# A change to a kernel

A Trainium2 kernel in raw Bass for eight cores. Each change is traced through the code before it is run; then its result is given, and at the end why.

## The inputs

The reference program's inputs, by name, type and shape, before any split over the cores:

~~~text
x: float32 [16, 64, 512]
ctx_4096: float32 [16, 64, 512]
mask_1x1xSxS2_bk0: bool [1, 1, 64, 64]
L0_ffn_weight: float32 [512, 512]
L0_ffn_bias: float32 [512]
L0_ffn_centroids: float32 [64, 512]
L0_ffn_assignments: int32 [512]
L1_xattn_Wq: float32 [512, 4096]
L1_xattn_Wk: float32 [512, 1024]
L1_xattn_Wv: float32 [512, 1024]
L1_xattn_Wo: float32 [4096, 512]
L1_xattn_q_norm_w: float32 [128]
L1_xattn_k_norm_w: float32 [128]
L1_ffn_W: float32 [512, 512]
L1_ffn_b: float32 [512]
L1_ffn_A: float32 [64, 512]
L1_ffn_B: float32 [512, 64]
L1_ffn_gate_w: float32 [4, 512]
L1_ffn_gate_b: float32 [4]
L2_xattn_Wq: float32 [512, 4096]
L2_xattn_Wk: float32 [512, 1024]
L2_xattn_Wv: float32 [512, 1024]
L2_xattn_Wo: float32 [4096, 512]
L2_ffn_W_gate: float32 [1376, 512]
L2_ffn_W_up: float32 [1376, 512]
L2_ffn_W_down: float32 [512, 1376]
L3_ffn_gate_w: int32 [512, 1792]
L3_ffn_gate_z: int32 [4, 1792]
L3_ffn_gate_s: float32 [4, 1792]
L3_ffn_up_w: int32 [512, 1792]
L3_ffn_up_z: int32 [4, 1792]
L3_ffn_up_s: float32 [4, 1792]
L3_ffn_down_w: int32 [1792, 512]
L3_ffn_down_z: int32 [14, 512]
L3_ffn_down_s: float32 [14, 512]
~~~

## The kernel

This version passes the check below. Parts that the changes do not touch are left out, as marked.

~~~python
from contextlib import ExitStack
import numpy as np
import concourse.bass as bass
from concourse import mybir
F32 = mybir.dt.float32
F32R = mybir.dt.float32r
BF16 = mybir.dt.bfloat16
I32 = mybir.dt.int32
U8 = mybir.dt.uint8
ALU = mybir.AluOpType
ACT = mybir.ActivationFunctionType
AX = mybir.AxisListType
P = 128
CORES = 8
B, C, N = 16, 64, 512
D = N
KT = D // P
T = B * C
NT = T // P
BATCHES = P // C
NC = 64
HG, HD, GROUPS = 4, 128, 8
FF = 1376
# ... lines 24 to 30 left out
PIECE = 2 * D
RAW, HIGH = 8, 3
# ... lines 33 to 35 left out
        last = pe.matmul(ps, m.xT[:, k, :], w[:, i * width:(i + 1) * width], start=(k == 0), stop=(k == KT - 1))
    return last
def split_product(pe, ps, x, w, start, stop):
    pe.matmul(ps, x[0], w[0], start=start, stop=False)
    pe.matmul(ps, x[0], w[1], start=False, stop=False)
    return pe.matmul(ps, x[1], w[0], start=False, stop=stop)
# ... lines 42 to 46 left out
        self.beside = lambda eng, g: None
        self.steps_scalar = self.steps_vector = self.steps_tensor = self.steps_gpsimd = lambda eng, *more: {}
        self.scalar_early = self.vector_early = nothing
class Order:
    def __init__(self, eng, sem):
        self.eng, self.sem, self.count = eng, sem, 0
    def link(self, ins):
        ins.then_inc(self.sem, 1)
        self.count += 1
        self.eng.wait_ge(self.sem, self.count)
def run(schedule, parts):
    for step, i in schedule:
        if step in parts:
            parts[step](i)
# ... lines 61 to 65 left out
    for _ in range(3):
# ... lines 67 to 91 left out
class Piece:
    def __init__(self, rows, cols, src, used):
        self.rows, self.cols, self.src, self.used = slice(0, rows), slice(0, cols), src, used
class Stream:
    def __init__(self, m):
        self.raw = [m.sb(f"weights_{i}", [P, PIECE]) for i in range(RAW)]
        self.loaded = [m.sem(f"weights_{i}_loaded") for i in range(RAW)]
        self.hi = [m.sb(f"weights_high_{i}", [P, PIECE], F32R) for i in range(HIGH)]
        self.lo = [m.sb(f"weights_low_{i}", [P, PIECE], F32R) for i in range(HIGH)]
# ... lines 101 to 112 stand in the diff
            if n in self.between:
                self.between[n](sp)
            if n >= RAW:
                sp.wait_ge(*self.order[n - RAW].used)
            sp.dma_start(self.raw[n % RAW][piece.rows, piece.cols], piece.src).then_inc(self.loaded[n % RAW], 16)
    def plain(self, pe, name):
        n = self.at[name]
        pe.wait_ge(self.loaded[n % RAW], 16 * (n // RAW + 1))
        return self.raw[n % RAW]
    def high(self, act, name):
        n, k = self.at[name], self.split_of[name]
        act.wait_ge(self.loaded[n % RAW], 16 * (n // RAW + 1))
        if k >= HIGH:
            act.wait_ge(*self.splits[k - HIGH][1])
        act.activation(self.hi[k % HIGH][:, :], self.raw[n % RAW][:, :], ACT.Copy).then_inc(self.s_high, 1)
    def low(self, ve, name):
# ... lines 129 to 134 stand in the diff
        return self.hi[k % HIGH], self.lo[k % HIGH]
class Memory:
    def __init__(self, nc, ctx, dram):
        self.nc, self.ctx, self.d = nc, ctx, dram
        self.scope = ctx
        self.ctxT_own = self.sb("ctx_turned_own", [P, KT, P])
        self.xn = self.sb("x_normed", [P, D])
        self.xT = self.sb("x_normed_turned", [P, KT, P])
        self.xh, self.xl = (self.sb(f"x_turned_{h}", [P, KT, P], F32R) for h in ("high", "low"))
# ... lines 144 to 147 left out
        self.half, self.tmp = self.sb("rsqrt_half", [P, 8]), self.sb("rsqrt_tmp", [P, 8])
        self.ones_row, self.ones_col = self.sb("ones_row", [1, P]), self.sb("ones_col", [P, 1])
        self.ps = [ctx.enter_context(nc.psum_tensor(f"bank{i}", [P, 512], F32)) for i in range(8)]
        self.s_const, self.s_ident, self.s_ones = self.sem("constants_loaded"), self.sem("ident_loaded"), self.sem("ones_ready")
        self.s_order = self.sem("vector_order")
        self.s_xn, self.s_turned, self.s_xT = self.sem("x_normed"), self.sem("x_turned"), self.sem("xT_ready")
        self.s_xh, self.s_xl = self.sem("x_turned_high"), self.sem("x_turned_low")
        self.s_x, self.s_half = self.sem("x_final"), self.sem("first_half_used")
        self.halves = 0
        self.x_own = self.sb("x_own", [P, D])
        self.stream = Stream(self)
# ... lines 159 to 163 left out
        self.group_sems = {h: self.sem(f"group_{h}") for h in (
            "q", "kv", "projected", "v_copied", "q_ready", "k_ready", "q_turned", "k_turned", "qT_copied", "kT_copied",
            "scores", "exp", "rtotal", "probs_gpsimd", "probs_vector", "probs_turned", "probT_copied", "heads", "heads_copied")}
    def sb(self, name, shape, dt=F32):
        return self.scope.enter_context(self.nc.sbuf_tensor(f"sb_{name}", shape, dt))
    def sem(self, name):
        return self.ctx.enter_context(self.nc.semaphore(name))
def keep_running(m, pe, bank, n):
    for _ in range(n):
# ... lines 173 to 177 left out
        last = pe.transpose(m.ps[bank][:, k * P:(k + 1) * P], m.xn[:, k * P:(k + 1) * P], m.ident[:, :])
    last.then_inc(m.s_turned, 1)
def keep_turned(m, act, layer, bank):
    act.wait_ge(m.s_turned, turned(layer))
    act.activation(m.xT[:, :, :], m.ps[bank][:, :].rearrange("p (k t) -> p k t", k=KT), ACT.Copy).then_inc(m.s_xT, 1)
# ... lines 183 to 185 left out
def context_and_clusters(m, beside, keys):
    ph = Phase()
# ... lines 188 to 228 left out
    s_rows = [m.sem(f"l0_rows_loaded_{u}") for u in range(2)]
    s_own = m.sem("l0_own_rows_loaded")
    s_x2, s_c2 = ([m.sem(f"l0_{h}_loaded_{u}") for u in range(BUFFERS)] for h in ("x", "ctx"))
    s_high, s_low = m.sem("l0_high_parts"), m.sem("l0_low_parts")
    s_iota = m.sem("c0_iota")
    s_xn, s_score, s_nb, s_exp = m.sem("l0_xn"), m.sem("l0_scores"), m.sem("l0_nbias"), m.sem("l0_exp")
    s_turn, s_pT, s_val = m.sem("l0_probT"), [m.sem(f"l0_probT_copied_{u}") for u in range(2)], m.sem("l0_out")
    s_onorm, s_oT = m.sem("l0_out_normed"), m.sem("l0_out_turned")
    s_xn2, s_x2t, s_x2T = m.sem("c0_xn"), m.sem("c0_xn_turned"), m.sem("c0_xT")
    s_sd, s_sdr, s_sdc = m.sem("c0_deviation"), m.sem("c0_deviation_row"), m.sem("c0_deviation_row_copied")
    s_dot, s_shift, s_cexp, s_hits = m.sem("c0_dots"), m.sem("c0_shifted"), m.sem("c0_exp"), m.sem("c0_hits")
    s_cnt, s_miss, s_nmiss, s_flag = m.sem("c0_count"), m.sem("c0_missing_ready"), m.sem("c0_missing_sum"), m.sem("c0_flag")
    s_densec = m.sem("c0_dense_copied")
    s_dense, s_chitb, s_col, s_qsel = m.sem("c0_dense"), m.sem("c0_hit_wide"), m.sem("c0_column"), m.sem("c0_row_hit")
    s_oown, s_order = m.sem("c0_owner_ready"), m.sem("l0_vector_order")
    def stream():
# ... lines 245 to 248 left out
    ph.stream = stream
# ... lines 250 to 257 left out
    def sync(sp):
# ... lines 259 to 269 left out
        sp.dma_start(owner[:, :], m.d["c0_owner"].to_broadcast([NC, D])).then_inc(m.s_const, 16)
        sp.dma_start(m.x_own[:, :], m.d["x"][0:P, :]).then_inc(s_own, 16)
    ph.sync = sync
# ... lines 273 to 286 left out
    first = [("norm", (0, 1)), ("split", 0), ("norm", (1, 1 + BATCHES))]
# ... lines 288 to 300 left out
    def gpsimd(pool):
        def split(i):
            u, w = i % 2, slot(i)
            pool.wait_ge(s_high, 2 * i + 1)
            pool.tensor_tensor(cs[u][second_half, :], c2[w][second_half, :], cs[u][second_half, :].bitcast(F32), ALU.subtract).then_inc(s_low, 1)
            pool.wait_ge(s_low, 2 * i + 1)
            pool.wait_ge(s_high, 2 * i + 2)
            pool.tensor_tensor(xs[1][u][:, :], x2[w][:, :], xs[0][u][:, :].bitcast(F32), ALU.subtract).then_inc(s_low, 1)
# ... lines 309 to 313 left out
    ph.gpsimd = gpsimd
    def scalar(act):
# ... lines 316 to 320 left out
        def split(i):
# ... lines 322 to 325 left out
            act.activation(cs[u][:, :], c2[w][:, :], ACT.Copy).then_inc(s_high, 1)
            act.wait_ge(s_xn, i + 1)
            act.activation(xs[0][u][:, :], x2[w][:, :], ACT.Copy).then_inc(s_high, 1)
        def scores(s):
# ... lines 330 to 333 left out
            at = s - start_of(t)
# ... lines 335 to 368 left out
    ph.scalar = scalar
    def vector(ve, after):
        order = Order(ve, s_order)
# ... lines 372 to 392 left out
        def split(i):
            w = slot(i)
            ve.tensor_scalar(x2[w][:, :], x2[w][:, :], mean_var[:, w, 0:1], rstd[:, w:w + 1], ALU.subtract, ALU.mult).then_inc(s_xn, 1)
        def scores(s):
# ... lines 397 to 427 left out
        def rows(t):
# ... lines 429 to 437 left out
        def dots(t):
# ... lines 439 to 441 left out
            ve.tensor_scalar(hits[min(t, 1)][r, :], tail_ps[r, 0:NC], dmx[r, 0:1], None, ALU.subtract).then_inc(s_shift, 1)
# ... lines 443 to 482 left out
    ph.vector = vector
    def tensor(pe):
        def scores(s):
# ... lines 486 to 582 left out
    ph.tensor = tensor
    return ph
def attention(m, rotary, n, layer, beside, keys=None):
    ph = Phase()
# ... lines 587 to 594 left out
    _, kv_ps, qT_ps, kT_ps, s_ps, pT_ps, o_ps, y_ps = m.ps
    q_ps = [y_ps if g == 1 else m.ps[0] for g in range(G)]
    S = lambda h: m.sem(f"{n}_{h}")
    base = GROUPS if rotary else 0
    A = lambda h: m.group_sems[h]
# ... lines 600 to 603 left out
    s_pt, s_pT, s_o, s_oc = A("probs_turned"), A("probT_copied"), A("heads"), A("heads_copied")
    s_tab = S("tables_loaded")
    if rotary:
# ... lines 607 to 614 left out
        s_th, s_mk, s_rot, s_k0, s_o0 = S("tanh"), S("masked"), S("q_products"), S("k_products"), S("heads_first_batch")
    else:
        sq = m.sb(f"{n}_squares", [P, HG + 2, HD])
        ss, rs = m.sb(f"{n}_mean_square", [P, HG + 2]), m.sb(f"{n}_rms", [P, HG + 2])
        nw, wqk = m.sb(f"{n}_norm_w", [P, 2]), m.sb(f"{n}_norm_w_product", [P, 1])
        kvT = m.sb(f"{n}_kvT", [P, KT, BATCHES, 2, C])
        s_wqk, s_nb, s_sq = S("norm_w_product"), S("nbias"), S("squares")
        s_kvT = S("kvT_ready")
# ... lines 623 to 628 stand in the diff
        schedule += [("q_first", 1), ("turn_q", 0), ("turn_k", 0), ("scores", 0), ("q", 1), ("use_q", 1), ("kv", 1), ("turn_p", 0),
                     ("high_first", 2), ("high_rest", 2), ("low_x", 0), ("low_first", 2), ("heads", 0), ("low_rest", 2)]
    else:
        schedule += [*queries(1), ("turn_q", 0), ("turn_k", 0), ("use_q", 1), ("scores", 0), ("high_first", 2), ("low_x", 0), ("low_first", 2),
                     ("kv", 1), ("turn_p", 0), ("high_rest", 2), ("heads", 0), ("low_rest", 2)]
    for g in range(1, G):
        schedule += [("turn_q", g), ("turn_k", g)]
        schedule += [("q_first", g + 1)] if g + 1 < G else []
        schedule += [("scores", g)]
        schedule += [("q", g + 1), ("use_q", g + 1)] if g + 1 < G else [("project", g - 1)]
        schedule += [("high_first", g + 2), ("low_first", g + 2)] if not rotary else []
        schedule += [("kv", g + 1)] if g + 1 < G else []
# ... lines 641 to 647 stand in the diff
        schedule += [("keys", 0)] if g + 3 == G else []
    schedule += [("keys_values", 0), ("project", G - 1)]
    def pieces(step, g):
        return {"q_first": [f"{n}_wq{g}_0"], "q": [f"{n}_wq{g}_1"], "kv": [] if rotary else [f"{n}_wkv{g}"],
                "project": [f"{n}_wo{g}_0", f"{n}_wo{g}_1"], "project_first": [f"{n}_wo{g}_0"], "project_rest": [f"{n}_wo{g}_1"]}.get(step, [])
    def early_stream(g0, g1):
        for g in range(g0, g1):
            m.stream.add(f"{n}_wkv{g}", P, PIECE, w_d[g][:, 2 * PIECE:3 * PIECE], (s_early, g + 1))
# ... lines 656 to 663 left out
    def early_keep(act, g0, g1, bank):
        act.wait_ge(s_early, g1)
        act.activation(kvs[:, g0:g1, :], m.ps[bank][:, 0:(g1 - g0) * KV].rearrange("p (g c) -> p g c", g=g1 - g0), ACT.Copy).then_inc(s_kept, 1)
    def early_kept(eng, g):
        eng.wait_ge(s_kept, KEPT[g])
    ph.early_stream, ph.early_products, ph.early_keep, ph.early_kept = early_stream, early_products, early_keep, early_kept
    def stream():
        for step, g in schedule:
            first, last = {"q_first": (0, None), "q": (PIECE, s_q), "kv": (2 * PIECE, s_kv), "project": (3 * PIECE, s_wo),
                           "project_first": (3 * PIECE, None), "project_rest": (4 * PIECE, s_wo)}.get(step, (0, None))
# ... lines 674 to 680 stand in the diff
    ph.schedule = schedule
    def sync(sp):
        if rotary:
            sp.dma_start(cosk[:, :], m.d["cosk"]).then_inc(s_tab, 16)
            sp.dma_start(sink[:, :], m.d["sink"]).then_inc(s_tab, 16)
            for b in range(BATCHES):
                sp.dma_start(mask_in[b * C:(b + 1) * C, :], m.d["mask"]).then_inc(s_tab, 16)
        else:
            sp.dma_start(nw[:, :], m.d[f"{n}_norm_w"]).then_inc(s_tab, 16)
    ph.sync = sync
    def scalar_first(act):
        act.wait_ge(m.s_const, 64)
# ... lines 693 to 698 stand in the diff
        def use_q(g):
            if rotary:
                pool.wait_ge(s_rot, g + 1)
                if g:
                    pool.wait_ge(s_qt, base + g)
                pool.tensor_tensor(qn[:, :, :], qa[:, :, :], qb[:, :, :], ALU.add).then_inc(s_qn, 1)
        def scores(g):
# ... lines 706 to 712 stand in the diff
            act.wait_ge(m.s_xT, turned(layer))
            for b in range(BATCHES):
                act.activation(kvT[:, :, b, 1, :], m.xT[:, :, b * C:(b + 1) * C], ACT.Copy).then_inc(s_kvT, 1)
        def highs(steps, g):
            for step in steps:
                if splits(step, g):
                    m.stream.high(act, *pieces(step, g))
        def use_q(g):
            if rotary:
                if g == 0:
                    act.wait_ge(m.s_xT, turned(layer))
                    act.activation(m.xh[:, :, :], m.xT[:, :, :], ACT.Copy).then_inc(m.s_xh, 1)
            else:
# ... lines 726 to 728 left out
                act.activation(sq[:, 0:HG, :], q_ps[g][:, :].rearrange("p (h d) -> p h d", h=HG), ACT.Square).then_inc(s_sq, 1)
                if g == 0:
                    act.activation(m.xh[:, :, :], m.xT[:, :, :], ACT.Copy).then_inc(m.s_xh, 1)
                    act.wait_ge(s_kvT, 2 * BATCHES)
                    act.activation(kvh[:, :, :, :, :], kvT[:, :, :, :, :], ACT.Copy).then_inc(m.s_xh, 1)
        def kv(g):
            if not rotary:
                act.wait_ge(s_kv, base + g + 1)
                src = kv_ps[:, :].rearrange("p (b w) -> p b w", b=2)
                act.activation(sq[:, HG:HG + 2, :], src[:, :, 0:HD], ACT.Square).then_inc(s_sq, 1)
                act.activation(v[:, g % 2, :, :], src[:, :, HD:KV], ACT.Copy).then_inc(s_v, 1)
        def turn_q(g):
# ... lines 741 to 743 left out
            act.activation(qT[:, :, :, :].rearrange("p b h r -> p h b r"), qT_ps[:, :].rearrange("p (h b r) -> p h b r", h=HG, b=BATCHES),
                           ACT.Copy).then_inc(s_qT, 1)
        def turn_k(g):
            act.wait_ge(s_kt, base + g + 1)
            if rotary:
                act.activation(kT[:, 0, :], kT_ps[:, 0:P], ACT.Copy).then_inc(s_kT, 1)
            else:
                act.wait_ge(s_wqk, 1)
                act.activation(kT[:, :, :], kT_ps[:, 0:2 * P].rearrange("p (b t) -> p b t", b=2), ACT.Copy, scale=wqk[:, 0:1]).then_inc(s_kT, 1)
        def scores(g):
# ... lines 754 to 762 left out
                for j in range(4):
                    last = act.activation(prob[:, j, :], s_ps[:, j * KEYS:(j + 1) * KEYS], ACT.Exp, bias=nb[:, j:j + 1], accum_out=tot[:, j:j + 1])
                last.then_inc(s_e, 1)
        def high_first(g):
# ... lines 767 to 779 stand in the diff
        keep_turned(m, act, layer + 1, 0)
    ph.scalar = scalar
    def vector_early(ve, order):
        ve.wait_ge(s_tab, 64)
        order.link(ve.tensor_copy(mask[:, :], mask_in[:, :]))
        order.link(ve.tensor_reduce(anyk[:, :], mask[:, :], AX.X, ALU.max))
        order.link(ve.tensor_scalar(none[:, :], anyk[:, :], -1.0, 1.0, ALU.mult, ALU.add))
        order.link(ve.tensor_scalar(mask[:, :], mask[:, :], none[:, 0:1], -1.0, ALU.max, ALU.add))
# ... lines 788 to 790 left out
    ph.vector_early = vector_early
    def vector(ve, order):
# ... lines 793 to 800 left out
        half = HD // 2
        low, high = slice(0, half), slice(half, HD)
        def use_q(g):
            if rotary:
                src = q_ps[g][:, :].rearrange("p (h d) -> p h d", h=HG)
# ... lines 806 to 811 left out
                ve.tensor_tensor(qb[:, :, high], src[:, :, low], wide(sinq, high), ALU.mult).then_inc(s_rot, 1)
        def kv(g):
            if rotary:
# ... lines 815 to 820 left out
                ve.tensor_tensor(kb[:, high], k[:, low], sink[:, high], ALU.mult).then_inc(s_k0, 1)
                ve.wait_ge(s_k0, g + 1)
                ve.tensor_tensor(kn[:, 0, :], ka[:, :], kb[:, :], ALU.add).then_inc(s_kn, 1)
            else:
# ... lines 825 to 831 left out
                ve.tensor_tensor(qn[:, :, :], q_ps[g][:, :].rearrange("p (h d) -> p h d", h=HG),
                                 rs[:, 0:HG].unsqueeze(2).broadcast_to([P, HG, HD]), ALU.mult).then_inc(s_qn, 1)
                ve.wait_ge(s_v, base + g + 1)
                ve.tensor_tensor(kn[:, :, :], kv_ps[:, :].rearrange("p (b w) -> p b w", b=2)[:, :, 0:HD],
                                 rs[:, HG:w].unsqueeze(2).broadcast_to([P, 2, HD]), ALU.mult).then_inc(s_kn, 1)
        def scores(g):
# ... lines 838 to 840 left out
            if rotary:
                ve.wait_ge(s_th, g + 1)
                ve.tensor_tensor(prob[:, :, :], prob[:, :, :], mask[:, :].unsqueeze(1).broadcast_to([P, 4, KEYS]), ALU.add).then_inc(s_mk, 1)
# ... lines 844 to 850 left out
            ve.reciprocal(rt[:, :], tot[:, :]).then_inc(s_rt, 1)
            ve.wait_ge(s_rt, base + g + 1)
            over_total(ve, slice(0, 2)).then_inc(s_pv, 1)
        def heads(g):
            ve.wait_ge(s_o, base + g + 1)
# ... lines 856 to 862 stand in the diff
                    m.stream.low(ve, *pieces(step, g))
        def low_x(_):
            ve.wait_ge(m.s_xh, 3 if rotary else 1)
            ve.tensor_tensor(m.xl[:, :, :], m.xT[:, :, :], m.xh[:, :, :].bitcast(F32), ALU.subtract).then_inc(m.s_xl, 1)
            if not rotary:
                ve.wait_ge(m.s_xh, 2)
                ve.tensor_tensor(kvl[:, :, :, :, :], kvT[:, :, :, :, :], kvh[:, :, :, :, :].bitcast(F32), ALU.subtract).then_inc(m.s_xl, 1)
        def low_first(g):
# ... lines 871 to 873 left out
        run(ph.schedule, dict(use_q=use_q, kv=kv, scores=scores, heads=heads, low_x=low_x, low_first=low_first, low_rest=low_rest,
                              **beside.steps_vector(ve, order)))
# ... lines 876 to 879 left out
    ph.vector = vector
    def tensor(pe):
        def queries_of(g, ks):
            if splits("q", g):
                hi, lo = m.stream.parts(pe, f"{n}_wq{g}_{ks[0] // 2}")
# ... lines 885 to 898 left out
        def kv(g):
# ... lines 900 to 904 left out
            else:
                pe.wait_ge(s_kvT, 2 * BATCHES)
            if splits("kv", g):
                hi, lo = m.stream.parts(pe, f"{n}_wkv{g}")
                pe.wait_ge(m.s_xl, 2)
                for b in range(BATCHES):
                    for k in range(KT):
                        rows = [z[:, k, b, :, :].rearrange("p s r -> p (s r)") for z in (kvh, kvl)]
# ... lines 913 to 917 left out
            for b in range(BATCHES):
                for k in range(KT):
                    rows = kvT[:, k, b, :, :].rearrange("p s r -> p (s r)")
                    last = pe.matmul(kv_ps[:, b * KV:(b + 1) * KV], rows, w[:, k * KV:(k + 1) * KV], start=(k == 0), stop=(k == KT - 1))
            last.then_inc(s_kv, 1)
        def turn_q(g):
# ... lines 924 to 929 left out
        def turn_k(g):
# ... lines 931 to 936 left out
        def scores(g):
# ... lines 938 to 941 left out
            for b in range(BATCHES):
                for hp in range(2):
                    at = hp * 2 + b if rotary else b * 2 + hp
# ... lines 945 to 947 left out
        def turn_p(g):
# ... lines 949 to 952 left out
            for j in range(2 if rotary else 4):
                src = prob[:, 2 * j:2 * j + 2, :].rearrange("p b k -> p (b k)") if rotary else prob[:, j, :]
                last = pe.transpose(pT_ps[:, j * P:(j + 1) * P], src, m.ident[:, :])
            last.then_inc(s_pt, 1)
        def heads(g):
# ... lines 958 to 962 left out
            if g:
                pe.wait_ge(s_oc, base + g)
            for b in range(BATCHES):
                r = slice(b * C, (b + 1) * C)
                lhs, rhs = (kvs[r, g, HD:KV], pT[r, 0:256]) if rotary else (v[:, g % 2, b, :], pT[:, b * 256:(b + 1) * 256])
                if rotary and b:
                    pe.wait_ge(s_o0, g + 1)
                last = pe.matmul(o_ps[:, b * 256:(b + 1) * 256], lhs, rhs, start=True, stop=True)
                if rotary and b == 0:
# ... lines 972 to 977 stand in the diff
                last = pe.matmul(y_ps[:, :], o[:, h, :, :].rearrange("p b r -> p (b r)"), w[:, c],
                                 start=(g == 0 and h == 0), stop=(g == G - 1 and h == HG - 1))
            return last
        def project_first(g):
            pe.wait_ge(s_oc, base + g + 1)
# ... lines 983 to 985 left out
        def project(g):
            project_first(g)
            project_rest(g)
        run(ph.schedule, dict(q_first=q_first, q=q, kv=kv, turn_q=turn_q, turn_k=turn_k, scores=scores, turn_p=turn_p, heads=heads,
                               project=project, project_first=project_first, project_rest=project_rest, **beside.steps_tensor(pe)))
# ... lines 991 to 993 left out
    ph.tensor = tensor
    return ph
def ranked_linear(m, after):
    ph = Phase()
    ag, bb, gb = m.sb("r1_a_gate", [P, KT, RG]), m.sb("r1_b", [MR + 1, D]), m.sb("r1_gate_b", [P, 4])
    sc, eq, cum, ex = (m.sb(f"r1_{n}", [P, 4]) for n in ("scores", "is_best", "taken", "exp"))
    best, nbest, total, top, weight = (m.sb(f"r1_{n}", [P, 1]) for n in ("best", "nbest", "total", "top", "weight"))
    ranked, rT = m.sb("r1_ranked", [P, MR]), m.sb("r1_rankedT", [MR + 1, P])
    hg_ps, y_ps, rT_ps = m.ps[1], m.ps[2], m.ps[3]
    S = lambda h: m.sem(f"r1_{h}")
    s_small, s_init, s_hg, s_nb, s_ex, s_rk, s_rT, s_rc, s_y, s_w = (S(h) for h in (
        "small_loaded", "init", "hg", "nbest", "exp", "ranked", "rankedT", "rankedT_copied", "y", "w_used"))
    def stream():
# ... lines 1007 to 1009 left out
    ph.stream = stream
# ... lines 1011 to 1014 left out
    ph.sync = sync
    def scalar(act):
# ... lines 1017 to 1019 left out
        act.activation(rT[0:MR, :], rT_ps[0:MR, 0:P], ACT.Copy).then_inc(s_rc, 1)
        after.early_keep(act, 7, GROUPS, 1)
        keep_turned(m, act, 4, 5)
    ph.scalar = scalar
# ... lines 1024 to 1047 left out
    ph.vector = vector
    def tensor(pe):
# ... lines 1050 to 1063 left out
        pe.matmul(y_ps[:, :], rT[:, :], bb[:, :], start=False, stop=True).then_inc(s_y, 1)
        after.early_products(pe, 7, GROUPS, 1)
        turn_tokens(m, pe, 4, 5)
    ph.tensor = tensor
    return ph
def gated_feedforward(m, beside):
    ph = Phase()
    chunks = [(c, min(512, FF - c)) for c in range(0, FF, 512)]
    blocks = [(i, min(P, FF - i)) for i in range(0, FF, P)]
    PER = 512 // P
    sil = [m.sb(f"f2_silu_{u}", [P, 512]) for u in range(2)]
    hid = m.sb("f2_hidden", [P, FF])
    hT = m.sb("f2_hiddenT", [P, len(blocks), P])
    g_ps, u_ps, hT_ps, y_ps = m.ps[1:3], m.ps[3:5], m.ps[5:7], m.ps[7]
    S = lambda h: m.sem(f"f2_{h}")
    s_g, s_u, s_sil, s_hid, s_ht, s_hT, s_y = (S(h) for h in ("gate", "up", "silu", "hidden", "hidden_turned", "hiddenT_copied", "y"))
    s_scales = S("row_scales")
    pairs = lambda c: [blocks[b:min(b + 2, c * PER + PER)] for b in range(c * PER, min(len(blocks), (c + 1) * PER), 2)]
    schedule = [("gate", 0), ("up", 0), ("gate", 1), ("up", 1), ("turn", 0), ("gate", 2), ("up", 2), ("turn", 1), ("down", 0), ("down", 1), ("turn", 2), ("down", 2)]
    def pieces(step, c):
        return [f"f2_{step}{c}_{h}" for h in range(2 if step in ("gate", "up") else len(pairs(c)))] if step != "turn" else []
    def stream():
        for step, c in schedule:
            names = pieces(step, c)
            for h, name in enumerate(names):
                ends = {"gate": s_g, "up": s_u, "down": s_y}[step]
                used = (ends, c + 1) if h + 1 == len(names) else next_half(m)
# ... lines 1091 to 1098 left out
                else:
                    at, width = chunks[c]
                    first = KT * at + h * KT // 2 * width
                    m.stream.add(name, P, KT // 2 * width, m.d[f"f2_{step}"][:, first:first + KT // 2 * width], used)
    ph.stream = stream
    def turned_blocks(c):
        mine = blocks[c * PER:(c + 1) * PER]
        full = sum(rows == P for _, rows in mine)
        first = c * PER
        out = [(hT[:, first:first + full, :], hT_ps[c % 2][:, 0:full * P].rearrange("p (b t) -> p b t", t=P))]
        if full < len(mine):
            rows = mine[-1][1]
            out += [(hT[0:rows, first + full, :], hT_ps[c % 2][0:rows, full * P:(full + 1) * P])]
        return out
    def scalar(act):
        def gate(c):
            w = chunks[c][1]
            act.wait_ge(s_g, c + 1)
            if c >= 2:
                act.wait_ge(s_hid, c - 1)
            if c == 0:
                act.wait_ge(s_scales, 1)
            act.activation(sil[c % 2][:, 0:w], g_ps[c % 2][:, 0:w], ACT.Silu, scale=m.rstd[:, 0:1]).then_inc(s_sil, 1)
# ... lines 1122 to 1126 left out
        run(schedule, dict(gate=gate, turn=turn))
    ph.scalar = scalar
    def vector(ve, order):
        row_scales(m, ve, order)
        ve.sem_inc(s_scales, 1)
        def up(c):
            at, w = chunks[c]
            ve.wait_ge(s_sil, c + 1)
            ve.wait_ge(s_u, c + 1)
            ve.scalar_tensor_tensor(hid[:, at:at + w], u_ps[c % 2][:, 0:w], m.rstd[:, 0:1], sil[c % 2][:, 0:w], ALU.mult, ALU.mult).then_inc(s_hid, 1)
        def down(c):
            beside.beside(ve, c)
        run(schedule, dict(up=up, down=down))
# ... lines 1140 to 1142 left out
    ph.vector = vector
    def tensor(pe):
        pe.wait_ge(m.s_xT, turned(5))
        def project(c, name, ps, done):
            w = chunks[c][1]
            if c >= 2:
                pe.wait_ge(s_hid, c - 1)
# ... lines 1150 to 1152 left out
        def gate(c):
            project(c, "f2_gate", g_ps, s_g)
        def up(c):
            project(c, "f2_up", u_ps, s_u)
        def turn(c):
            pe.wait_ge(s_hid, c + 1)
# ... lines 1159 to 1163 left out
        def down(c):
            pe.wait_ge(s_hT, c + 1)
            for h, pair in enumerate(pairs(c)):
                w = m.stream.plain(pe, f"f2_down{c}_{h}")
                for at, (_, rows) in enumerate(pair):
                    b = c * PER + 2 * h + at
                    cols = slice(at * D, (at + 1) * D)
                    last = pe.matmul(y_ps[:, :], hT[0:rows, b, :], w[0:rows, cols], start=(b == 0), stop=(b == len(blocks) - 1))
                last.then_inc(*((s_y, 1) if h + 1 == len(pairs(c)) else (m.s_half, 1)))
        run(schedule, dict(gate=gate, up=up, turn=turn, down=down))
    ph.tensor = tensor
    return ph
def linear_attention(m, beside):
    ph = Phase()
    ek, ekT = m.sb("n3_k_exp", [P, D]), m.sb("n3_kT", [P, KT, P])
    HEADS = P // 8
# ... lines 1180 to 1183 left out
    ctx = m.sb("n3_ctx", [P, D])
    kT_ps, kv_ps, y_ps, yT_ps = m.ps[1], m.ps[5], m.ps[2], m.ps[3:5]
    S = lambda h: m.sem(f"n3_{h}")
    s_in, s_nb, s_ek, s_kt, s_kT, s_kv, s_kvm, s_eq, s_yT, s_yn, s_y = (S(h) for h in (
        "loaded", "nbias", "k_exp", "k_turned", "kT_copied", "kv", "kv_masked", "q_exp", "yT", "y_over_den", "y"))
    def load(sp):
        sp.dma_start(blocks[:, :], m.d["blocks"]).then_inc(s_in, 16)
        sp.dma_start(ctx[:, :], m.d["ctx"]).then_inc(s_in, 16)
    ph.load = load
    def steps_scalar(act):
        def keys_exp(_):
            act.wait_ge(s_nb, 1)
            act.activation(ek[:, :], ctx[:, :], ACT.Exp, bias=nb[:, 0:1], accum_out=tot[:, :]).then_inc(s_ek, 1)
        def keys_turn(_):
            act.wait_ge(s_kt, 1)
            act.activation(ekT[:, :, :], kT_ps[:, :].rearrange("p (k c) -> p k c", k=KT), ACT.Copy).then_inc(s_kT, 1)
        return dict(keys_exp=keys_exp, keys_turn=keys_turn)
    ph.steps_scalar = steps_scalar
# ... lines 1202 to 1206 left out
        return dict(keys=keys)
    ph.steps_vector = steps_vector
# ... lines 1209 to 1214 left out
    ph.vector_masked = vector_masked
    def steps_tensor(pe):
# ... lines 1217 to 1226 left out
        return dict(keys_turn=keys_turn, keys_values=keys_values)
    ph.steps_tensor = steps_tensor
# ... lines 1229 to 1231 left out
    ph.scalar = scalar
    def vector(ve, order):
        beside.vector_early(ve)
        for h in range(2):
            ks = slice(2 * h, 2 * h + 2)
            src = yT_ps[h][:, 0:2 * (P + HEADS)].rearrange("p (k n) -> p k n", k=2)
# ... lines 1238 to 1246 left out
    ph.vector = vector
# ... lines 1248 to 1262 left out
    ph.tensor = tensor
    return ph
def quantised_feedforward(m):
    ph = Phase()
    PARTS = 3
# ... lines 1268 to 1284 left out
    DEEP = 3
    LAG = 4
    sil = m.sb("f3_silu", [P, 2, P])
    hid, hrem = (m.sb(f"f3_{h}", [P, DEEP, P]) for h in ("hidden", "hidden_rest"))
    hp = [m.sb(f"f3_hidden_part_{i}", [P, DEEP, P], BF16) for i in range(PARTS)]
    scaled = [a.rearrange("p b h r -> p (b h) r").rearrange("p (g x) r -> p g (x r)", g=KT) for a in (m.qT,)] + [m.pT[:, :].rearrange("p (g t) -> p g t", g=KT)]
    g_ps, u_ps, d_ps = m.ps[0:2], m.ps[2:4], m.ps[5:7]
    misc_ps = m.ps[7]
    S = lambda h: m.sem(f"f3_{h}")
# ... lines 1294 to 1301 stand in the diff
        pool.dma_start(zz[:, :, :].rearrange("r j n -> r (j n)"), m.d["f3_zero_rows"]).then_inc(s_zz, 16)
    ph.load_zeros = load_zeros
    def load(sp):
        for dst, src in ((sgu[:, :, :, :], m.d["f3_scales"].rearrange("p (j t g) -> p j t g", j=2, t=QT)),
                         (sd[:, :, :], m.d["f3_down_scales"].rearrange("p (k g) -> p k g", k=KT)),
# ... lines 1307 to 1310 left out
            sp.dma_start(dst, src).then_inc(s_small, 16)
    ph.load = load
    def load_weights(pool, i):
        pool.dma_start(w[:, 2 * i:2 * i + 2, :], m.d["f3_w"][2 * i:2 * i + 2].rearrange("t p n -> p t n")).then_inc(s_w[i // 2], 16)
    ph.load_weights = load_weights
    schedule = []
    for t in range(QT + 3):
# ... lines 1318 to 1320 left out
        schedule += [("down", t - 3)] if t >= 3 else []
    def gpsimd(pool):
        def gate_up(t):
            u = t % 2
            pool.wait_ge(s_us, t + 1)
            pool.tensor_tensor(scaled[u][:, 0:2, :], scaled[u][:, 0:2, :], scaled[u][:, 2:4, :], ALU.add).then_inc(s_add, 1)
            pool.wait_ge(s_add, 2 * t + 1)
# ... lines 1328 to 1339 stand in the diff
        act.wait_ge(m.s_turned, turned(7))
        src = m.ps[0][:, :].rearrange("p (k t) -> p k t", k=KT)
        act.activation(xT[:, :, :], src, ACT.Copy).then_inc(m.s_xT, 1)
        act.activation(xp[0][:, :, :], src, ACT.Copy).then_inc(s_parts, 1)
        act.wait_ge(s_rem, 1)
        act.activation(xp[1][:, :, :], rem[:, :, :], ACT.Copy).then_inc(s_parts, 1)
        def gate_up(t):
            u = t % 2
            act.wait_ge(s_u, t + 1)
            if t >= 2:
                act.wait_ge(s_hid, t - 1)
            for g in range(KT):
                last = act.activation(scaled[u][:, g, :], u_ps[u][:, g * P:(g + 1) * P], ACT.Copy, scale=sgu[:, 1, t, g:g + 1])
            last.then_inc(s_us, 1)
            act.wait_ge(s_acc, KT * (t + 1))
            act.activation(sil[:, u, :], acc[:, u, :], ACT.Silu).then_inc(s_sil, 1)
        def hidden(t):
            w = t % DEEP
# ... lines 1358 to 1368 stand in the diff
    ph.scalar = scalar
    def scale_zeros(ve):
        ve.wait_ge(s_small, 128)
        ve.scalar_tensor_tensor(szd[:, :], szd_z[:, :], -1.0, szd[:, :], ALU.mult, ALU.mult).then_inc(s_sz, 1)
        ve.tensor_copy(in_tile_b[:, :, :], in_tile[:, :, :]).then_inc(s_sz, 1)
    ph.scale_zeros = scale_zeros
    def vector(ve, order):
        ve.wait_ge(s_parts, 1)
        ve.wait_ge(m.s_xT, turned(7))
        ve.tensor_tensor(rem[:, :, :], xT[:, :, :], xp[0][:, :, :], ALU.subtract).then_inc(s_rem, 1)
        ve.wait_ge(s_parts, 2)
        ve.wait_ge(s_rem, 1)
        ve.tensor_tensor(xp[2][:, :, :], rem[:, :, :], xp[1][:, :, :], ALU.subtract).then_inc(s_rem, 1)
        sums = misc_ps[0:ROWS, 0:P]
        ve.wait_ge(s_xs, 1)
        for i in range(2):
            ve.tensor_copy(xs_part[i][:, :], sums if i == 0 else xs_rest[0][:, :]).then_inc(s_xsp, 1)
            ve.wait_ge(s_xsp, i + 1)
            ve.scalar_tensor_tensor(xs_rest[i][:, :], xs_part[i][:, :], minus_above[:, i:i + 1], sums if i == 0 else xs_rest[0][:, :],
                                    ALU.mult, ALU.add).then_inc(s_xsr, 1)
# ... lines 1389 to 1391 left out
        def gate_up(t):
            u, w = t % 2, t % DEEP
            ve.wait_ge(s_g, t + 1)
# ... lines 1395 to 1398 left out
            for g in range(KT):
                part, scale = g_ps[u][:, g * P:(g + 1) * P], sgu[:, 0, t, g:g + 1]
                if g == 0:
                    gate = ve.tensor_scalar(a, part, scale, None, ALU.mult)
                else:
                    gate = ve.scalar_tensor_tensor(a, part, scale, a, ALU.mult, ALU.add)
                gate.then_inc(s_acc, 1)
                if before >= 0:
                    add_down(before, g)
                if g + 1 < KT:
                    ve.wait_ge(s_acc, KT * t + g + 1)
        def hidden(t):
            u, w = t % 2, t % DEEP
# ... lines 1412 to 1418 stand in the diff
            scale = sd[:, k, t:t + 1]
            if t == 0:
                ins = ve.tensor_scalar(a, ps, scale, None, ALU.mult)
            else:
                if k == 0:
                    ve.wait_ge(s_dacc, t)
                ins = ve.scalar_tensor_tensor(a, ps, scale, a, ALU.mult, ALU.add)
# ... lines 1426 to 1432 left out
        run(schedule, dict(gate_up=gate_up, hidden=hidden, down=down))
        ve.wait_ge(s_y, 1)
        ve.tensor_tensor(m.x_own[:, :], m.x_own[:, :], m.ps[1][:, :], ALU.add).then_inc(m.s_x, 1)
    ph.vector = vector
    def tensor(pe):
# ... lines 1438 to 1447 left out
        def gate_up(t):
# ... lines 1449 to 1453 left out
            for j, (ps, done, taken) in enumerate(((g_ps, s_g, s_acc), (u_ps, s_u, s_us))):
# ... lines 1455 to 1457 left out
                for g in range(KT):
                    c = (j * KT + g) * P
                    for i in range(PARTS):
                        last = pe.matmul(ps[u][:, g * P:(g + 1) * P], w[:, t, c:c + P], xp[i][:, g, :], start=False, stop=(g == KT - 1 and i == PARTS - 1))
# ... lines 1462 to 1468 stand in the diff
                last = pe.matmul(misc_ps[0:QT, P:2 * P], in_tile_b[:, t, :], hp[i][:, u, :], start=(t == 0 and i == 0), stop=(t == QT - 1 and i == PARTS - 1))
            last.then_inc(s_hs, 1)
            if t >= 2:
                pe.wait_ge(s_dacc, t - 1)
            for k in range(KT):
                c = 2 * D + k * P
# ... lines 1475 to 1477 left out
        run(schedule, dict(gate_up=gate_up, down=down))
        pe.wait_ge(s_hsc, 1)
        pe.wait_ge(s_acc, KT * QT)
# ... lines 1481 to 1485 left out
    ph.tensor = tensor
    return ph
def build(nc, dram, out):
    with ExitStack() as ctx:
        m = Memory(nc, ctx, dram)
        m.f3_w = m.sb("f3_w", [P, QT, 3 * D], BF16)
        s_stored = m.sem("stored")
        beside, beside_first, beside_latent, beside_gated, beside_linear = (Phase() for _ in range(5))
# ... lines 1494 to 1499 stand in the diff
            layer.stream()
        beside_first.scalar_early = latent.scalar_first
        def beside_gpsimd(pool, g):
            if g < QT // 2:
                quantised.load_weights(pool, g)
        beside_latent.beside, beside_latent.vector_early = beside_gpsimd, rotary.vector_early
# ... lines 1506 to 1508 left out
        beside.beside = clear_late
        def load_late(sp):
            sp.wait_ge(m.group_sems["q"], GROUPS + 1)
# ... lines 1512 to 1514 left out
        beside.steps_scalar, beside.steps_vector, beside.steps_tensor = linear.steps_scalar, linear.steps_vector, linear.steps_tensor
        beside.vector_last = linear.vector_masked
        beside_gated.beside = lambda ve, c: quantised.scale_zeros(ve) if c == 0 else None
# ... lines 1518 to 1520 left out
        def _(sp):
# ... lines 1522 to 1528 left out
        def _(act):
# ... lines 1530 to 1532 left out
        def _(ve):
# ... lines 1534 to 1539 left out
        def _(pool):
# ... lines 1541 to 1543 left out
        def _(pe):
# ... lines 1545 to 1547 left out
def lay_out(v):
# ... lines 1549 to 1569 left out
    gate, up, down = a["L2_ffn_W_gate"].T, a["L2_ffn_W_up"].T, a["L2_ffn_W_down"].T
# ... lines 1571 to 1588 left out
    x, ctx = (a[s].reshape(NT, P, D) for s in ("x", "ctx_4096"))
# ... lines 1590 to 1592 left out
    for core in range(CORES):
# ... lines 1594 to 1609 left out
~~~

## The check

Each version is built for the chip and then run in the instruction-level simulator with its race detector on. The run must end, and the outputs must be finite and agree with the reference within bounds. A version can fail by a data race, a semaphore race, a deadlock, NaN or inf, wrong values, a read of memory that it has not written, or a refusal by the build. The simulator fills memory that was never written with NaN and refuses most reads of bytes that still belong to an earlier tile.

## Change 1, to the kernel above

~~~diff
--- before.py
+++ after.py
@@ -101,12 +101,20 @@
         self.s_high, self.s_low = m.sem("weights_high"), m.sem("weights_low")
         self.order, self.at, self.between = [], {}, {}
         self.splits, self.split_of = [], {}
-    def add(self, name, rows, cols, src, used, split=False):
+        self.s_out_high, self.s_out_low = m.sem("weights_out_high"), m.sem("weights_out_low")
+        self.out_splits, self.out_of = [], {}
+    def out_rings(self, m):
+        self.out_lo, self.out_hi = ([m.sb(f"weights_out_{h}_{i}", [P, PIECE], F32R) for i in range(2)] for h in ("low", "high"))
+    def add(self, name, rows, cols, src, used, split=False, out=False):
         self.at[name] = len(self.order)
         if split:
             self.split_of[name] = len(self.splits)
             self.splits.append((name, used))
             used = (self.s_low, len(self.splits))
+        if out:
+            self.out_of[name] = len(self.out_splits)
+            self.out_splits.append((name, used))
+            used = (self.s_out_low, len(self.out_splits))
         self.order.append(Piece(rows, cols, src, used))
     def load(self, sp):
         for n, piece in enumerate(self.order):
@@ -129,6 +137,20 @@
         n, k = self.at[name], self.split_of[name]
         ve.wait_ge(self.s_high, k + 1)
         ve.tensor_tensor(self.lo[k % HIGH][:, :], self.raw[n % RAW][:, :], self.hi[k % HIGH][:, :].bitcast(F32), ALU.subtract).then_inc(self.s_low, 1)
+    def out_high(self, act, name):
+        n, k = self.at[name], self.out_of[name]
+        act.wait_ge(self.loaded[n % RAW], 16 * (n // RAW + 1))
+        if k >= 2:
+            act.wait_ge(*self.out_splits[k - 2][1])
+        act.activation(self.out_hi[k % 2][:, :], self.raw[n % RAW][:, :], ACT.Copy).then_inc(self.s_out_high, 1)
+    def out_low(self, pool, name):
+        n, k = self.at[name], self.out_of[name]
+        pool.wait_ge(self.s_out_high, k + 1)
+        pool.tensor_tensor(self.out_lo[k % 2][:, :], self.raw[n % RAW][:, :], self.out_hi[k % 2][:, :].bitcast(F32), ALU.subtract).then_inc(self.s_out_low, 1)
+    def out_parts(self, pe, name):
+        k = self.out_of[name]
+        pe.wait_ge(self.s_out_low, k + 1)
+        return self.out_hi[k % 2], self.out_lo[k % 2]
     def parts(self, pe, name):
         k = self.split_of[name]
         pe.wait_ge(self.s_low, k + 1)
@@ -623,6 +645,7 @@
         kvh, kvl = (m.sb(f"{n}_kvT_{h}", [P, KT, BATCHES, 2, C], F32R) for h in ("high", "low"))
     w_d = m.d[f"{n}_w"]
     splits = lambda step, g: g < GROUPS and g >= NATIVE and step in (("q_first", "q") if rotary else ("q_first", "q", "kv"))
+    out_split = lambda g: rotary and 1 <= g < GROUPS - 1
     queries = lambda g: [("q_first", g), ("q", g)]
     schedule = [("kv", 0), *queries(0), ("use_q", 0)] if rotary else [*queries(0), ("use_q", 0), ("kv", 0)]
     if rotary:
@@ -641,7 +664,7 @@
         schedule += [("keys_turn", 0)] if g + 1 == G else []
         schedule += [("project_first", g - 1)] if rotary and g + 1 < G else []
         schedule += [("turn_p", g)]
-        schedule += [("high_first", g + 2), ("high_rest", g + 2), ("low_first", g + 2)] if rotary else [("high_rest", g + 2)]
+        schedule += [("high_first", g + 2), ("high_rest", g + 2), ("out_splits", g), ("low_first", g + 2)] if rotary else [("high_rest", g + 2)]
         schedule += [("keys_exp", 0)] if g + 2 == G else []
         schedule += [("project_rest" if rotary else "project", g - 1)] if g + 1 < G else []
         schedule += [("heads", g), ("low_rest", g + 2)]
@@ -674,7 +697,8 @@
             names = pieces(step, g)
             for h, name in enumerate(names):
                 used = (last, base + g + 1) if last and h + 1 == len(names) else next_half(m)
-                m.stream.add(name, P, PIECE, w_d[g][:, first + h * PIECE:first + (h + 1) * PIECE], used, split=splits(step, g))
+                m.stream.add(name, P, PIECE, w_d[g][:, first + h * PIECE:first + (h + 1) * PIECE], used, split=splits(step, g),
+                             out=out_split(g) and step.startswith("project"))
         if keys:
             keys.early_stream(5, 7)
     ph.stream = stream
@@ -693,6 +717,11 @@
         for b in range(BATCHES):
             act.activation(kvT[:, :, b, 0, :], m.ctxT_own[:, :, b * C:(b + 1) * C], ACT.Copy).then_inc(s_kvT, 1)
     ph.scalar_first = scalar_first
+    def allocate_out():
+        nonlocal oh, ol
+        oh, ol = (m.sb(f"{n}_heads_{h}", [P, HG, BATCHES, C], F32R) for h in ("high", "low"))
+    oh = ol = None
+    ph.allocate_out = allocate_out
     def over_total(eng, j):
         return eng.tensor_tensor(prob[:, j, :], prob[:, j, :], rt[:, j].unsqueeze(2).broadcast_to([P, 2, KEYS]), ALU.mult)
     def gpsimd(pool):
@@ -706,7 +735,11 @@
             pool.wait_ge(s_rt, base + g + 1)
             over_total(pool, slice(2, 4)).then_inc(s_pn, 1)
             beside.beside(pool, g)
-        run(ph.schedule, dict(use_q=use_q, scores=scores, **beside.steps_gpsimd(pool)))
+        def out_lows(g):
+            if out_split(g):
+                for half in range(2):
+                    m.stream.out_low(pool, f"{n}_wo{g}_{half}")
+        run(ph.schedule, dict(use_q=use_q, scores=scores, out_splits=out_lows, **beside.steps_gpsimd(pool)))
     ph.gpsimd = gpsimd
     def scalar(act):
         if not rotary:
@@ -767,13 +800,17 @@
             highs(("q_first",), g)
         def high_rest(g):
             highs(("q", "kv"), g)
+        def out_highs(g):
+            if out_split(g):
+                for half in range(2):
+                    m.stream.out_high(act, f"{n}_wo{g}_{half}")
         def turn_p(g):
             cols = 4 * KEYS
             act.wait_ge(s_pt, base + g + 1)
             if g:
                 act.wait_ge(s_o, base + g)
             act.activation(pT[:, 0:cols], pT_ps[:, 0:cols], ACT.Copy).then_inc(s_pT, 1)
-        run(ph.schedule, dict(use_q=use_q, kv=kv, turn_q=turn_q, turn_k=turn_k, scores=scores, turn_p=turn_p, high_first=high_first, high_rest=high_rest,
+        run(ph.schedule, dict(use_q=use_q, kv=kv, turn_q=turn_q, turn_k=turn_k, scores=scores, turn_p=turn_p, high_first=high_first, high_rest=high_rest, out_splits=out_highs,
                                **beside.steps_scalar(act)))
         if keys:
             keys.early_keep(act, 5, 7, 4)
@@ -856,7 +893,12 @@
             if g:
                 ve.wait_ge(s_wo, base + g)
             src = o_ps[:, :].rearrange("p (b h r) -> p b h r", b=BATCHES, h=HG)
-            ve.tensor_copy(o[:, :, :, :].rearrange("p h b r -> p b h r"), src).then_inc(s_oc, 1)
+            by_batch = lambda t: t[:, :, :, :].rearrange("p h b r -> p b h r")
+            if out_split(g):
+                order.link(ve.tensor_copy(by_batch(oh), src))
+                ve.tensor_tensor(by_batch(ol), src, by_batch(oh).bitcast(F32), ALU.subtract).then_inc(s_oc, 1)
+            else:
+                ve.tensor_copy(by_batch(o), src).then_inc(s_oc, 1)
         def lows(steps, g):
             for step in steps:
                 if splits(step, g):
@@ -972,6 +1014,12 @@
                     last.then_inc(s_o0, 1)
             last.then_inc(s_o, 1)
         def two_heads(g, half):
+            if out_split(g):
+                hi, lo = m.stream.out_parts(pe, f"{n}_wo{g}_{half}")
+                for h in (2 * half, 2 * half + 1):
+                    c = slice(h % 2 * D, (h % 2 + 1) * D)
+                    last = split_product(pe, y_ps[:, :], [z[:, h, :, :].rearrange("p b r -> p (b r)") for z in (oh, ol)], (hi[:, c], lo[:, c]), False, False)
+                return last
             w = m.stream.plain(pe, f"{n}_wo{g}_{half}")
             for h in (2 * half, 2 * half + 1):
                 c = slice(h % 2 * D, (h % 2 + 1) * D)
@@ -1294,8 +1342,9 @@
     s_w = [S(f"w_loaded_{i}") for i in range((QT + 3) // 4)]
     s_small, s_sz, s_zz = S("small_loaded"), S("scale_zero_ready"), S("zero_rows_loaded")
     s_parts, s_rem, s_xs, s_xsp, s_xsr = S("x_parts"), S("x_rest"), S("x_sums"), S("x_sums_part"), S("x_sums_rest")
-    s_g, s_u, s_acc, s_sil, s_hid, s_hp0, s_hp1, s_hp2, s_hrem = (S(h) for h in (
-        "gate", "up", "scaled", "silu", "hidden", "hidden_part_0", "hidden_part_1", "hidden_part_2", "hidden_rest"))
+    s_g, s_u, s_acc, s_sil, s_hid, s_hpa, s_hpp = (S(h) for h in (
+        "gate", "up", "scaled", "silu", "hidden", "hidden_parts_scalar", "hidden_parts_gpsimd"))
+    first_done, second_done = (lambda t: 2 * t + 1), (lambda t: 2 * t + 2)
     s_us, s_add = S("up_scaled"), S("up_added")
     s_d, s_dacc, s_hs, s_hsc, s_y = (S(h) for h in ("down", "down_scaled", "hidden_sums", "hidden_sums_copied", "y"))
     def load_zeros(pool):
@@ -1328,12 +1377,12 @@
             pool.tensor_tensor(scaled[u][:, 0, :], scaled[u][:, 0, :], scaled[u][:, 1, :], ALU.add).then_inc(s_add, 1)
         def hidden(t):
             w = t % DEEP
-            pool.wait_ge(s_hp0, t + 1)
-            pool.tensor_tensor(hrem[:, w, :], hid[:, w, :], hp[0][:, w, :], ALU.subtract).then_inc(s_hrem, 1)
+            pool.wait_ge(s_hpa, first_done(t))
+            pool.tensor_tensor(hrem[:, w, :], hid[:, w, :], hp[0][:, w, :], ALU.subtract).then_inc(s_hpp, 1)
         def last_parts(t):
             w = t % DEEP
-            pool.wait_ge(s_hp1, t + 1)
-            pool.tensor_tensor(hp[2][:, w, :], hrem[:, w, :], hp[1][:, w, :], ALU.subtract).then_inc(s_hp2, 1)
+            pool.wait_ge(s_hpa, second_done(t))
+            pool.tensor_tensor(hp[2][:, w, :], hrem[:, w, :], hp[1][:, w, :], ALU.subtract).then_inc(s_hpp, 1)
         run(schedule, dict(gate_up=gate_up, hidden=hidden, last_parts=last_parts))
     ph.gpsimd = gpsimd
     def scalar(act):
@@ -1358,11 +1407,11 @@
             act.wait_ge(s_hid, t + 1)
             if t >= DEEP:
                 act.wait_ge(s_d, t - DEEP + 1)
-            act.activation(hp[0][:, w, :], hid[:, w, :], ACT.Copy).then_inc(s_hp0, 1)
+            act.activation(hp[0][:, w, :], hid[:, w, :], ACT.Copy).then_inc(s_hpa, 1)
         def last_parts(t):
             w = t % DEEP
-            act.wait_ge(s_hrem, t + 1)
-            act.activation(hp[1][:, w, :], hrem[:, w, :], ACT.Copy).then_inc(s_hp1, 1)
+            act.wait_ge(s_hpp, first_done(t))
+            act.activation(hp[1][:, w, :], hrem[:, w, :], ACT.Copy).then_inc(s_hpa, 1)
         run(schedule, dict(gate_up=gate_up, hidden=hidden, last_parts=last_parts))
         act.wait_ge(s_hs, QT)
         act.activation(hs[:, :], misc_ps[0:QT, P:2 * P], ACT.Copy).then_inc(s_hsc, 1)
@@ -1412,7 +1461,7 @@
             ve.wait_ge(s_sil, t + 1)
             ve.wait_ge(s_add, 2 * t + 2)
             if t >= DEEP:
-                ve.wait_ge(s_hrem, t - DEEP + 1)
+                ve.wait_ge(s_hpp, first_done(t - DEEP))
             ve.tensor_tensor(hid[:, w, :], sil[:, u, :], scaled[u][:, 0, :], ALU.mult).then_inc(s_hid, 1)
         def add_down(t, k):
             a, ps = out_acc[:, k, :], d_ps[t % 2][:, k * P:(k + 1) * P]
@@ -1462,7 +1511,7 @@
                 last.then_inc(done, 1)
         def down(t):
             u = t % DEEP
-            pe.wait_ge(s_hp2, t + 1)
+            pe.wait_ge(s_hpp, second_done(t))
             if t == 0:
                 pe.wait_ge(s_sz, 2)
             for i in range(PARTS):
@@ -1494,6 +1543,10 @@
         rotary = attention(m, True, "a2", 4, beside)
         with ExitStack() as m.scope:
             first, latent, ranked = context_and_clusters(m, beside_first, rotary), attention(m, False, "a1", 2, beside_latent, rotary), ranked_linear(m, rotary)
+        m.scope = ctx
+        with ExitStack() as m.scope:
+            m.stream.out_rings(m)
+            rotary.allocate_out()
         m.scope = ctx
         gated, linear, quantised = gated_feedforward(m, beside_gated), linear_attention(m, beside_linear), quantised_feedforward(m)
         for layer in (first, latent, ranked, rotary, gated):
~~~

### Trace

1. The diff, hunk by hunk.
 - `Stream.__init__`/`add`: new semaphores `s_out_high`, `s_out_low`; `out_rings` makes four `[P, PIECE]` F32R tiles; an `out` piece is released by `s_out_low`.
 - `out_high`/`out_low`/`out_parts`: act rounds raw to `out_hi`, pool subtracts into `out_lo`, PE waits.
 - `out_split`: rotary groups 1 to 6. The schedule gets `("out_splits", g)`; the stream passes `out=`.
 - `allocate_out`: `oh`, `ol`, `[P, HG, BATCHES, C]` F32R.
 - pool, act, vector and PE in rotary use these.
 - quantised: `s_hp0`, `s_hp1`, `s_hp2`, `s_hrem` become `s_hpa`, `s_hpp` with counts 2t+1 and 2t+2.
 - `build`: a second temporary scope holds the rings and `oh`/`ol`.

2. Semaphore count. Added: two in the stream. In quantised, four become two. The net is zero, so the limit on semaphores is no tighter than before.

3. The merged semaphores. `s_hpa` is raised only by act, in `hidden(t)` and `last_parts(t)`; `s_hpp` only by pool in the same steps. Is 2t+1 the hidden part of t? With the order hidden 0, last_parts 0, hidden 1, last_parts 1 the counts are 1, 2, 3, 4 and fit. With hidden 1 ahead of last_parts 0, `second_done(0)` = 2 would be met by hidden 1. The lines building that schedule are left out, so this stays open and is given no weight. Under the first order, PE's wait for 2t+2 on `s_hpp` covers `hp[2]`, and through pool's wait on `s_hpa` also `hp[1]` and `hp[0]`.

4. The stream ring. Piece n reuses the buffer of n-8. In the middle of rotary an iteration streams `q_first`, `q`, and two `wo` pieces, four in all. So `wo{g}_1` waits for `wo{g-2}_1`, which is released by `s_out_low` at iteration g-2, or by plain use for group 0. Act needs `wo{g}` at `out_splits(g)`, by which time that release has been issued. Could the wait on the ring slot close a cycle? `out_high` with k = 2(g-1)+1 waits for the use of `wo{g-1}_1`, signalled by `project_rest(g-1)` on PE. That follows `turn_p(g)` on PE, and needs `heads(g-1)` and `out_low` of g-1, all earlier. Act has already issued its `high_rest(g+2)`. No cycle appears.

5. The raw buffer is released when pool has finished `out_low`. Pool waits `s_out_high >= k + 1`, so act's read of raw is done too. The out ring's two slots are protected by `act.wait_ge(*self.out_splits[k - 2][1])`: PE's use of k-2 is over, and PE itself waited for pool's `s_out_low`. That closes the reuse within the ring.

6. Arithmetic and operands. `oh` is written by `order.link(ve.tensor_copy(...))`, which makes vector wait before it reads `oh` for `ol`; `src` in PSUM is the one PSUM tensor input there. Pool touches only SBUF. `two_heads` passes `start=False, stop=False`; group 0 starts the sum with a plain product and group 7 ends it, since neither satisfies `1 <= g < GROUPS - 1`. `oh = ol = None` stands in `attention`, so `nonlocal` has its binding, and `allocate_out` runs before the engine bodies are traced. These close.

7. Where do the new tiles lie? The new scope opens after the first/latent/ranked scope has closed and closes before `gated, linear, quantised` are allocated. Both therefore start at the same free base, taking allocation to be in order from the freed top. Relative bytes per partition:
 - `out_lo[0]`, `out_lo[1]`: 0 to 8192; `out_hi[0]`: 8192 to 12288; `out_hi[1]`: 12288 to 16384.
 - `oh`: 4·2·64·4 = 2048 bytes, 16384 to 18432; `ol`: 18432 to 20480.
 - `f2_silu` twice 2048: 0 to 4096; `f2_hidden` 1376·4 = 5504: to 9600; `f2_hiddenT` 11·128·4 = 5632: to 15232.
 - `n3_k_exp` (`ek`) 2048: 15232 to 17280; `n3_kT` (`ekT`): 17280 to 19328; further linear tiles follow.
 
 Gated's tiles cover `out_lo` and most of `out_hi`, and are used after rotary. Linear's tiles are the question: `ek` shares 15232 to 16384 with `out_hi[1]` (columns 736 to 1023) and 16384 to 17280 with `oh`. `ekT` shares 17280 to 18432 with `oh` and 18432 to 19328 with `ol`.

8. Is linear idle during rotary? No: `beside.steps_scalar, beside.steps_vector, beside.steps_tensor = linear.steps_scalar, ...`, and the rotary schedule holds `("keys_exp", 0)] if g + 2 == G`. With eight groups that is g = 6, placed right after `("out_splits", 6)` and `low_first`. The line setting G is left out; the uses with `GROUPS` (base, `early_keep(act, 7, GROUPS, 1)`) fit eight.
 
 Act at g = 6:
 - `out_high` for half 1, k = 2·5+1 = 11, writes `out_hi[1]` and raises `s_out_high` to 12.
 - `keys_exp` waits `s_nb >= 1` (vector's keys step of g = 5) and writes `ek` through `act.activation(ek[:, :], ctx[:, :], ACT.Exp, ...)`.
 
 Pool reads `out_hi[1]` in `out_low` after `s_out_high >= 12`, and PE reads it in `project_rest` of group 6, issued at iteration 7 after `scores(7)`. Does `keys_exp` wait for either? Its only wait is `s_nb`. Nothing orders its write against pool's read of the shared bytes. In addition, `oh` is written by vector in `heads(6)`, whose source needs `turn_p(6)`; the bytes 16384 to 17280 of `oh` and `ek` have no order between vector and act's exp either.
 
 The engines run in parallel and are kept apart only by semaphores, as the Trainium skill's architecture overview states. So this is an unordered pair, and PE would also receive exponentials in place of weights.

9. Other linear tiles. From 19328 to 20480, still inside `ol`, lie the tiles that follow `ekT`, in lines left out. `load_late` waits only `m.group_sems["q"] >= GROUPS + 1`, the first rotary query, before its loads; the lines that name the loads are left out, so a further overlap of a DMA with `ol` is likely but not needed. `ekT` is milder: PE's `keys_turn` comes after `project(6)` in the schedule, and act waits `s_kt`, so PE's last reads of `oh` and `ol` have gone by.

10. Weighing. The ring counts, the PE accumulation and the vector link hold on the printed lines. The shared bytes of `ek` with `out_hi[1]` and `oh` do not: act's `keys_exp` is ordered by `s_nb` alone against the pool reader and the vector writer. The forecast is a data race in SBUF, with wrong values as its consequence. A read refused as another tile's data is a second way it could surface, and the unprinted quantised schedule is a lesser doubt.

Verdict before the run: it fails with a data race (chance of passing: 10 in 100).

### Result

The version failed with a data race.

~~~text
RaceCondition: Single-core race (core 0)
WRITE(sb_a2_heads_low) without proper synchronization with prior op WRITE(sb_n3_blocks) that updates n3_loaded to 16, but this WRITE only waited on n3_loaded >= 0. The prior op is SDMA packets on HWDGE queue of SP (qSPDynamicHW) engines 0,1,2,3,4,5,6,7,8,9,10,11,12,13,14,15 (#83 on engine 0).
Prior Instruction I-189 :  SP DMACopy wait:S[group_q]>=9 out=[dt.float32@sb_n3_blocks_set:[[128, 128], [1, 128]]] in=[dt.float32@in_blocks_set:[[128, 128], [1, 128]]] queue=qSPDynamicHW mode=Copy oob_is_err=True cce_op=AluOpType.bypass single_packet=False ant_dge_precooked=True  update:S[n3_loaded]+=16
Current Instruction I-3157 : DVE TensorTensor wait:S[vector_order]>=173 out=[dt.float32r@sb_a2_heads_low_set:[[512, 128], [64, 2], [128, 4], [1, 64]]] in=[dt.float32@bank6_set:[[512, 128], [1, 512]], dt.float32@sb_a2_heads_high_set:[[512, 128], [64, 2], [128, 4], [1, 64]]] op=AluOpType.subtract  update:S[group_heads_copied]++1
~~~

## Trying a fix

Step 9 found this as likely: `I-189`, a DMA released by `group_q` >= 9, fills `sb_n3_blocks`; `I-3157` writes `sb_a2_heads_low` over it, waiting only `vector_order` >= 173. Linear's and quantised's tiles need bytes outside the temporary scope; gated alone may reuse it.

~~~diff
--- before.py
+++ after.py
@@ -1545,9 +1545,10 @@
             first, latent, ranked = context_and_clusters(m, beside_first, rotary), attention(m, False, "a1", 2, beside_latent, rotary), ranked_linear(m, rotary)
         m.scope = ctx
+        linear, quantised = linear_attention(m, beside_linear), quantised_feedforward(m)
         with ExitStack() as m.scope:
             m.stream.out_rings(m)
             rotary.allocate_out()
         m.scope = ctx
-        gated, linear, quantised = gated_feedforward(m, beside_gated), linear_attention(m, beside_linear), quantised_feedforward(m)
+        gated = gated_feedforward(m, beside_gated)
         for layer in (first, latent, ranked, rotary, gated):
             layer.stream()
~~~

Linear's and quantised's tiles now stay allocated while the rings, `oh` and `ol` are placed, so `blocks` and `ek` share no byte with them. Gated's 15232 bytes reuse only ring bytes, after PE's last reads. The space for the later tiles grows by 20480 - 15232 = 5248 bytes per partition, which likely fits. Linear and quantised now cover other tiles of the earlier phases, likely finished by then. The left-out quantised schedule behind `s_hpa` and `s_hpp` remains the larger doubt. Chance of passing: 73 in 100.

The patched version passed the check.

The run confirms that the patched order of allocation ends the race and fits; it was not run on a chip. The patch cures the fault by giving linear's and quantised's tiles their own bytes, adds no wait and keeps the whole change. It gives up some sharing of space: 5248 bytes more for the later tiles, not shown to be the kernel's peak. That quantised needed moving rests on left-out lines and was not tested alone.

## Why change 1 failed

The rule: a scope's bytes may be handed to later tiles only if every use of those is ordered against the scope's uses of the bytes that they share; here each has to be first touched after the scope's last use of them. `load_late` waits only for rotary's first query, while the rings, `oh` and `ol` serve groups 1 to 6. Before the change nothing of rotary's lay there, and that wait had only the earlier scope's tiles to clear.

A chip would be harmed (not run): by the code, either the DMA spoils `ol`, or `ol` spoils the once-loaded `blocks`. That unsynchronised access to the same memory is a hazard comes from the Trainium skill's architecture overview.

The trace in hindsight. Step 7 decided it: its sums (15232, 17280, 19328, 20480) recount correctly. Step 8 led with `ek` against `out_hi[1]` and `oh`; the run reported instead the kind of pair that step 9 left as "likely but not needed", a DMA on `ol`. The `ek` pair is unreported, likely real on the printed waits, and gone in the patched version, where `ek` is allocated before the scope opens.

Step 3 rested on left-out schedule lines; the patched version keeps the merged `s_hpa` and `s_hpp` and passes, so the doubt raised there and in the forecast did not show in the simulator. Step 7's common base was an assumption that the message supports; step 8's count of eight groups follows from `GROUPS` only if the left-out G equals it.

To carry over. When scratch is placed in a scope that closes before later tiles are allocated, add up both layouts from the shared base and check that every overlapping later tile, prefetched loads and beside-steps included, is first written only after the scratch's last use of the shared bytes.
